# A change to a kernel

A Trainium2 kernel in raw Bass. Each change is traced through the code before it is run; then its result is given, and at the end why.

## The inputs

The reference program's inputs, by name, type and shape:

~~~text
x: float32 [30000, 128]
src: int32 [30000]
dst: int32 [30000]
node_vec1: float32 [30000, 1]
L0_gnn_W_fc: float32 [128, 128]
L0_gnn_gamma: float32 [128]
L0_gnn_beta: float32 [128]
L1_gnn_W1: float32 [256, 128]
L1_gnn_b1: float32 [128]
L1_gnn_W2: float32 [128, 1]
L1_gnn_b2: float32 [1]
L1_gnn_gamma: float32 [128]
L1_gnn_beta: float32 [128]
~~~

## The kernel

This version passes the check below. Parts that the changes do not touch are left out, as marked.

~~~python
from contextlib import ExitStack
import concourse.bass as bass
from concourse import mybir
F32 = mybir.dt.float32
BF16 = mybir.dt.bfloat16
I32 = mybir.dt.int32
ALU = mybir.AluOpType
ACT = mybir.ActivationFunctionType
P = 128
EPS = 1e-5
N_CONSTS = 12
BN_STEPS = 7
BANK_PAIR = [0, 2, 4, 6, 2]
ACT_NORM_FROM = 3
BIG = 1.6e38
PEELED = 2
ROWS = 125
TPC = 4
CHUNK = ROWS * TPC
ESLOTS = 3
NPART = 120
TPN = 5
NSLOTS = 5
def later(k, n):
    return not isinstance(k, int) or k >= n
def pipeline(eng, count, slots, *stages):
    def step(k, u, i):
        for lag, fn in stages:
            if later(k, lag) and (not isinstance(k, int) or k - lag < count):
                fn(k - lag, (u - lag) % slots, i + (u - lag) // slots)
    for k in range(PEELED * slots):
        step(k, k % slots, k // slots)
    with eng.Fori(PEELED, count // slots) as i:
        for u in range(slots):
            step(i * slots + u, u, i)
    for k in range(count, count + max(lag for lag, _ in stages)):
        step(k, k % slots, k // slots)
def loads_done(i):
    return 16 * (i + 1)
def gnn_two_layers(nc, x, src, dst, snorm, w_fc, gamma0, beta0, w1, b1, w2, b2, gamma1, beta1, out):
    N, D = x.shape
    E = src.shape[0]
    assert N == E and D == P and E % (CHUNK * ESLOTS) == 0
    EC = E // CHUNK
    ET = E // ROWS
    PER_PART = N // NPART
    NCH = PER_PART // TPN
    EROWS = E // NPART
    HALVES = EROWS // ROWS
    assert HALVES == 2 and NCH % NSLOTS == 0 and PER_PART * NPART == N
    keep_dram = nc.dram_tensor("keep_scratch", (E,), BF16, kind="Internal").ap()
    gate_dram = nc.dram_tensor("gate_scratch", (E,), BF16, kind="Internal").ap()
    hout_dram = nc.dram_tensor("hout_scratch", (N, D), F32, kind="Internal").ap()
    x1_dram = nc.dram_tensor("x1_scratch", (N, D), F32, kind="Internal").ap()
    agg_dram = nc.dram_tensor("agg_scratch", (N, D), F32, kind="Internal").ap()
    def node_chunk(table, c):
        return table.rearrange("(p j) f -> p j f", p=NPART)[:, bass.ds(c * TPN, TPN), :]
    with ExitStack() as ctx:
        def sb(name, shape, dt=F32):
            return ctx.enter_context(nc.sbuf_tensor(name, shape, dt))
        def sem(name):
            return ctx.enter_context(nc.semaphore(name))
        def sems(name, n):
            return [sem(f"{name}{i}") for i in range(n)]
        psum = ctx.enter_context(nc.psum_tensor("psum", [P, 8 * 512], F32))
        banks = [psum[:, 512 * i:512 * (i + 1)] for i in range(8)]
        CW = TPN * D
        node_table = sb("node_table", [P, NCH * CW])
        def node_cols(c):
            return node_table[:, bass.ds(c * CW, TPN * NPART)]
        def node_rows(c):
            return node_table[0:NPART, bass.ds(c * CW, CW)].rearrange("p (j f) -> p j f", f=D)
        def node_row(c, j):
            return node_table[0:NPART, bass.ds(c * CW + j * D, D)]
        ARENA = 16400
        arena = sb("arena", [P, ARENA])
        def carve(sizes):
            at, views = 0, []
            for n in sizes:
                views.append(arena[:, at:at + n])
                at += n
            assert at <= ARENA, at
            return views
        SRC, DST, END = range(3)
        idx_all = sb("idx_all", [P, EC + ESLOTS, 3, TPC], I32)
        idx_now = sb("idx_now", [P, ESLOTS, 3, TPC], I32)
        ident = sb("ident", [P, P])
# ... lines 88 to 96 left out
        g1_row = sb("g1_row", [NPART, D])
        be1_row = sb("be1_row", [NPART, D])
        snorm_sb = sb("snorm_sb", [NPART, PER_PART])
        A = carve([EROWS] * 9)
        src_i, dst_i, nxt_i, prv_i = (a[0:NPART].bitcast(I32) for a in A[0:4])
        src_f, dst_f, same_f, end_f = (a[0:NPART] for a in A[4:8])
        bf = A[8][0:NPART].bitcast(BF16)
        keep_b, gate_b = bf[:, 0:EROWS], bf[:, EROWS:2 * EROWS]
        ZER = max(TPN, TPC) * D
        V = carve([TPC * D] * 9 + [CHUNK] * 5 + [CHUNK + 1] * 3 + [CHUNK] * 9 + [CHUNK // 2] * 3 + [ZER])
        rows_s = [v.rearrange("p (t f) -> p t f", f=D) for v in V[0:3]]
        rows_d = [v.rearrange("p (t f) -> p t f", f=D) for v in V[3:6]]
        rows_y = [v.rearrange("p (t f) -> p t f", f=D) for v in V[6:9]]
# ... lines 110 to 112 left out
        den, num, y_t = V[19:22], V[22:25], V[25]
        hid, att_w = V[12], V[13]
        msg = V[17]
        aggT = V[19:22]
        gate_t = [v.bitcast(BF16) for v in V[26:29]]
        zeros = V[29]
        NV = carve([TPN * D] * (4 * NSLOTS) + [PER_PART * 6] + [PER_PART] * 6)
        relu_c, exp_c = ([v[:, 0:TPN * NPART] for v in NV[NSLOTS * i:NSLOTS * (i + 1)]] for i in (1, 2))
        nview = [v[0:NPART].rearrange("p (j f) -> p j f", f=D) for v in NV[0:4 * NSLOTS]]
        nx, nv, ne, no = (nview[NSLOTS * i:NSLOTS * (i + 1)] for i in range(4))
        st1 = NV[20][0:NPART].rearrange("p (j s) -> p j s", s=6)
        m_s, m_d, v_s, v_q, rstd1, mb1 = (v[0:NPART] for v in NV[21:27])
        st0 = sb("st0", [P, 2 * NCH, 6])
        st3 = sb("st3", [NPART, NSLOTS, TPN, 6])
        st2 = sb("st2", [NPART, NSLOTS, TPN, 6])
        mvA, mvB = (sb(n, [NPART, NSLOTS, TPN, 2]) for n in ("mvA", "mvB"))
# ... lines 129 to 139 left out
        gates_stored = sem("gates_stored")
        zeros_ready = sem("zeros_ready")
        hout_zeroed = sem("hout_zeroed")
        agg_zeroed = sem("agg_zeroed")
        block = ctx.enter_context(nc.Block())
        def edge_sems(n):
            return dict(
                gathered=sems(f"gathered{n}_", ESLOTS), gates=sems(f"gates{n}_", ESLOTS),
                scattered=sems(f"scattered{n}_", ESLOTS), staged=sem(f"staged{n}"),
                turned=sem(f"turned{n}"), copied=sem(f"copied{n}"), product=sem(f"product{n}"),
                zs_copied=sem(f"zs_copied{n}"), weight=sem(f"weight{n}"), y_turned=sem(f"y_turned{n}"),
                y_rows=sem(f"y_rows{n}"), y_ready=sem(f"y_ready{n}"), logit=sem(f"logit{n}"))
        L0, L1 = edge_sems(0), edge_sems(1)
        e_ready, carry_ready, gmax_ready, delta_ready = (sem(s) for s in ("e_ready", "carry_ready", "gmax_ready", "delta_ready"))
        act_step, exps_ready, w_ready, den_ready, num_ready = (sem(s) for s in ("act_step", "exps_ready", "w_ready", "den_ready", "num_ready"))
# ... lines 155 to 169 left out
        def _(sp):
            col = lambda v: v.rearrange("(p o) -> p o", o=1)
            loads = [(src_i, src.rearrange("(p j) -> p j", p=NPART)),
# ... lines 173 to 175 left out
                     (g0_col, col(gamma0)), (be0_col, col(beta0)),
                     (g1_row[:, :], gamma1.partition_broadcast(NPART)),
                     (be1_row[:, :], beta1.partition_broadcast(NPART)),
                     (snorm_sb[:, :], snorm.rearrange("(p j) o -> p (j o)", p=NPART))]
            assert len(loads) == N_CONSTS
            for to, fr in loads:
                sp.dma_start(to, fr).then_inc(consts, 16)
            sp.wait_ge(minus_one, 1)
            last = (NPART - 1) * EROWS
            sp.dma_start(nxt_i[0:NPART - 1, :], dst[1:last + 1].rearrange("(p j) -> p j", j=EROWS)).then_inc(shifted, 16)
            sp.dma_start(nxt_i[NPART - 1:NPART, 0:EROWS - 1], dst[last + 1:E].rearrange("(p j) -> p j", p=1)).then_inc(shifted, 16)
            sp.dma_start(prv_i[0:1, 1:EROWS], dst[0:EROWS - 1].rearrange("(p j) -> p j", p=1)).then_inc(shifted, 16)
            sp.dma_start(prv_i[1:NPART, :], dst[EROWS - 1:E - 1].rearrange("(p j) -> p j", j=EROWS)).then_inc(shifted, 16)
            sp.wait_ge(tables, 6)
            sp.dma_start(keep_dram.rearrange("(p j) -> p j", p=NPART), keep_b).then_inc(gates_stored, 16)
            sp.dma_start(gate_dram.rearrange("(p j) -> p j", p=NPART), gate_b).then_inc(gates_stored, 16)
            sp.wait_ge(gates_stored, 32)
            sp.wait_ge(zeros_ready, 1)
            def gate_load(L, table, used, zero=None):
                def step(k, u, i):
                    if later(k, ESLOTS):
                        sp.wait_ge(used, k - ESLOTS + 1)
                    sp.dma_start(gate_t[u][:, 0:CHUNK], table[bass.ds(k * CHUNK, CHUNK)].partition_broadcast(P)).then_inc(L["gates"][u], 16)
                    if zero is not None:
                        sp.dma_start(zero[bass.ds(k * CHUNK, CHUNK), :].rearrange("(p t) f -> p t f", t=TPN),
                                     zeros[0:CHUNK // TPN, 0:CW].rearrange("p (t f) -> p t f", f=D)).then_inc(agg_zeroed, 16)
                return step
            pipeline(sp, EC, ESLOTS, (0, gate_load(L0, gate_dram, gmax_ready, agg_dram)))
            for u in range(ESLOTS):
                sp.wait_ge(L0["scattered"][u], 16 * TPC * (EC // ESLOTS))
            def hout_load(c, u, i):
                if later(c, NSLOTS):
                    sp.wait_ge(scaled, c - NSLOTS + 1)
                sp.dma_start(nx[u], node_chunk(hout_dram, c)).then_inc(hout_loaded[u], 16)
            pipeline(sp, NCH, NSLOTS, (0, hout_load))
            def x_load(c, u, i):
# ... lines 212 to 216 left out
            with sp.Fori(0, NCH) as c:
                sp.wait_ge(norm_dve, c + 1)
                sp.wait_ge(norm_act, c + 1)
                sp.dma_start(node_chunk(x1_dram, c), node_rows(c)).then_inc(x1_stored, 16)
            pipeline(sp, EC, ESLOTS, (0, gate_load(L1, keep_dram, L1["y_ready"])))
            for u in range(ESLOTS):
                sp.wait_ge(L1["scattered"][u], 16 * TPC * (EC // ESLOTS))
            def agg_load(c, u, i):
                if later(c, NSLOTS):
                    sp.wait_ge(n2["normA"], c - NSLOTS + 1)
                sp.dma_start(nx[u], node_chunk(agg_dram, c)).then_inc(agg_loaded[u], 16)
# ... lines 228 to 234 left out
        def _(pool):
            pool.memset(nxt_i, -1)
            pool.memset(prv_i, -1).then_inc(minus_one, 1)
            pool.memset(zeros, 0.0).then_inc(zeros_ready, 1)
            pool.memset(ident[:, :], 0.0).then_inc(ident_zero, 1)
            pool.wait_ge(ident_zero, 1)
            pool.affine_select(out=ident[:, :], in_=ident[:, :], compare_op=ALU.not_equal, fill=1.0, base=0,
                               pattern=[[-1, P]], channel_multiplier=1).then_inc(ident_ready, 1)
            def gather(L, table, k, u, i):
                if later(k, ESLOTS):
                    pool.wait_ge(L["turned"], k - ESLOTS + 1)
                    pool.nop(nofuse=True)
                if later(k, 2 * ESLOTS):
                    pool.wait_ge(L["scattered"][u], (i - 1) * 16 * TPC)
                pool.tensor_copy(idx_now[0:ROWS, u, :, :],
                                 idx_all[0:ROWS, bass.ds(k, 1), :, :].rearrange("r o n t -> r (o n) t")).then_inc(L["staged"], 1)
                pool.wait_ge(L["staged"], k + 1)
                pool.nop(nofuse=True)
                for t in range(TPC):
                    for n, rows in ((SRC, rows_s), (DST, rows_d)):
                        pool.indirect_dma_start(
                            out=rows[u][0:ROWS, t, :], out_offset=None, in_=table,
                            in_offset=bass.IndirectOffsetOnAxis(ap=idx_now[0:ROWS, u, n, t:t + 1], axis=0),
                        ).then_inc(L["gathered"][u], 16)
            def scatter(L, table, k, u):
                pool.wait_ge(L["y_rows"], k + 1)
                pool.nop(nofuse=True)
                for t in range(TPC):
                    pool.indirect_dma_start(
                        out=table, out_offset=bass.IndirectOffsetOnAxis(ap=idx_now[0:ROWS, u, END, t:t + 1], axis=0),
                        in_=rows_y[u][0:ROWS, t, :], in_offset=None, bounds_check=N - 1, oob_is_err=False,
                    ).then_inc(L["scattered"][u], 16)
            def edge_pass(L, table, result, zeroed, chunks):
                for k in range(PEELED * ESLOTS):
                    gather(L, table, k, k % ESLOTS, k // ESLOTS)
                    if k == ESLOTS:
                        pool.wait_ge(zeroed, 16 * chunks)
                    if k >= ESLOTS:
                        scatter(L, result, k - ESLOTS, k % ESLOTS)
                with pool.Fori(PEELED, EC // ESLOTS) as i:
                    for u in range(ESLOTS):
                        gather(L, table, i * ESLOTS + u, u, i)
                        scatter(L, result, i * ESLOTS + u - ESLOTS, u)
                for u in range(ESLOTS):
                    pool.wait_ge(L["scattered"][u], (EC // ESLOTS - 1) * 16 * TPC)
                    pool.tensor_copy(idx_now[0:ROWS, u, END, :], idx_all[0:ROWS, EC + u, END, :]).then_inc(L["staged"], 1)
                    pool.wait_ge(L["staged"], EC + u + 1)
                    scatter(L, result, EC - ESLOTS + u, u)
            pool.wait_ge(idx_ready, 3)
            pool.wait_ge(gates_stored, 32)
            edge_pass(L0, x, hout_dram, hout_zeroed, NCH)
            pool.wait_ge(x1_stored, 16 * NCH)
            edge_pass(L1, x1_dram, agg_dram, agg_zeroed, EC)
            def add_rows(c, u, i):
                pool.wait_ge(agg_loaded[u], loads_done(i))
                pool.nop(nofuse=True)
                pool.tensor_tensor(nx[u], nx[u], node_rows(c), ALU.add).then_inc(n2["att"], 1)
                if later(c, NSLOTS):
                    pool.wait_ge(n2["mvB"], c - NSLOTS + 1)
                    pool.nop(nofuse=True)
                pool.tensor_tensor(ne[u], node_rows(c), be1_row[:, :].unsqueeze(1).to_broadcast([NPART, TPN, D]), ALU.add).then_inc(n2["xb"], 1)
            pipeline(pool, NCH, NSLOTS, (0, add_rows))
        @block.tensor
        def _(pe):
# ... lines 299 to 301 left out
            for n, tab in enumerate((src_f, dst_f, end_f)):
                for h in range(HALVES):
                    mm = pe.transpose(banks[n][0:ROWS, h * NPART:(h + 1) * NPART],
                                      tab[:, h * ROWS:(h + 1) * ROWS], ident[0:NPART, 0:NPART])
                mm.then_inc(idx_turned, 1)
            pe.transpose(banks[3][:, 0:P], w_fc_sb[:, :], ident[:, :]).then_inc(idx_turned, 1)
            def turn(L, k, u, i):
                pe.wait_ge(L["gathered"][u], (i + 1) * 32 * TPC)
                if later(k, 1):
                    pe.wait_ge(L["copied"], k)
                for bank, rows in ((0, rows_s), (1, rows_d)):
                    for t in range(TPC):
                        mm = pe.transpose(banks[bank][:, t * ROWS:(t + 1) * ROWS], rows[u][0:ROWS, t, :], ident[0:ROWS, 0:ROWS])
                mm.then_inc(L["turned"], 1)
            def turn_back(L, k, ys):
                pe.wait_ge(L["y_ready"], k + 1)
                if later(k, 1):
                    pe.wait_ge(L["y_rows"], k)
                for t in range(TPC):
                    mm = pe.transpose(banks[4][0:ROWS, t * D:(t + 1) * D], ys[:, t * ROWS:(t + 1) * ROWS], ident[:, :])
                mm.then_inc(L["y_turned"], 1)
            def step0(k, u, i):
                turn(L0, k, u, i)
                pe.wait_ge(L0["copied"], k + 1)
                if later(k, 1):
                    pe.wait_ge(L0["zs_copied"], k)
                    pe.wait_ge(e_ready, k)
                pe.matmul(banks[2][:, 0:CHUNK], w_fcT[:, :], xsT, start=True, stop=True)
                pe.matmul(banks[3][:, 0:CHUNK], w_fcT[:, :], xdT, start=True, stop=True).then_inc(L0["product"], 1)
                if later(k, 1):
                    turn_back(L0, k - 1, y_t)
            pe.wait_ge(idx_ready, 4)
            pipeline(pe, EC, ESLOTS, (0, step0))
            turn_back(L0, EC - 1, y_t)
            def turn_nodes(c, u, i):
                pe.wait_ge(scaled, c + 1)
                if later(c, 2):
                    pe.wait_ge(kept, c - 1)
                pair = BANK_PAIR[u]
                for j in range(TPN):
                    mm = pe.transpose(banks[pair + j // 3][:, (j % 3) * NPART:(j % 3 + 1) * NPART],
                                      nv[u][:, j, :], ident[0:NPART, 0:NPART])
                mm.then_inc(node_turned, 1)
            pe.wait_ge(L0["y_rows"], EC)
            pipeline(pe, NCH, NSLOTS, (0, turn_nodes))
            def turn_elu(c, u, i):
# ... lines 348 to 351 left out
                for j in range(TPN):
                    mm = pe.transpose(psum[0:NPART, pair * 512 + j * D:pair * 512 + (j + 1) * D],
                                      relu_c[u][:, j * NPART:(j + 1) * NPART], ident[:, :])
                mm.then_inc(elu_turned, 1)
            pipeline(pe, NCH, NSLOTS, (0, turn_elu))
            def step1(k, u, i):
                turn(L1, k, u, i)
                pe.wait_ge(L1["copied"], k + 1)
                if later(k, 1):
                    pe.wait_ge(L1["zs_copied"], k)
                pe.matmul(banks[2][:, 0:CHUNK], w1_sb[:, 0, :], xsT, start=True, stop=False)
                pe.matmul(banks[2][:, 0:CHUNK], w1_sb[:, 1, :], xdT, start=False, stop=True).then_inc(L1["product"], 1)
                if later(k, 1):
                    turn_back(L1, k - 1, aggT[(u - 1) % ESLOTS])
                pe.wait_ge(L1["zs_copied"], k + 1)
                if later(k, 1):
                    pe.wait_ge(L1["weight"], k)
                pe.matmul(banks[3][:, 0:CHUNK], w2_wide[:, :], hid, start=True, stop=True).then_inc(L1["logit"], 1)
            pe.wait_ge(s_ready, NCH)
            pipeline(pe, EC, ESLOTS, (0, step1))
            turn_back(L1, EC - 1, aggT[(EC - 1) % ESLOTS])
        @block.scalar
        def _(act):
            act.wait_ge(zeros_ready, 1)
            with act.Fori(0, NCH) as c:
                act.dma_start(node_chunk(hout_dram, c), zeros[0:NPART, 0:CW].rearrange("p (j f) -> p j f", f=D)).then_inc(hout_zeroed, 16)
            def copy_in(L, k, free, lag):
                act.wait_ge(L["turned"], k + 1)
                if later(k, lag):
                    act.wait_ge(free, k + 1 - lag)
                act.copy(xsT, banks[0][:, 0:CHUNK])
                act.copy(xdT, banks[1][:, 0:CHUNK]).then_inc(L["copied"], 1)
            def copy_rows(L, k, u, i):
                act.wait_ge(L["y_turned"], k + 1)
                if later(k, ESLOTS):
                    act.wait_ge(L["scattered"][u], i * 16 * TPC)
                act.copy(rows_y[u][0:ROWS], banks[4][0:ROWS, :].rearrange("p (t f) -> p t f", f=D)).then_inc(L["y_rows"], 1)
            def step0(k, u, i):
                copy_in(L0, k, L0["product"], 1)
                act.wait_ge(L0["product"], k + 1)
                if later(k, 1):
                    act.wait_ge(w_ready, k)
                act.copy(zsT, banks[2][:, 0:CHUNK]).then_inc(L0["zs_copied"], 1)
                if later(k, 1):
                    copy_rows(L0, k - 1, (u - 1) % ESLOTS, i if u else i - 1)
                act.wait_ge(delta_ready, k + 1)
                if later(k, 1):
                    act.wait_ge(num_ready, k)
                act.activation(c_t, delta, ACT.Relu).then_inc(act_step, 1)
                act.activation(ex_t, delta, ACT.Relu, scale=-1.0).then_inc(act_step, 1)
                act.wait_ge(act_step, 2 * k + 2)
                act.activation(c_t, c_t, ACT.Exp, scale=-1.0)
                act.activation(ex_t, ex_t, ACT.Exp, scale=-1.0).then_inc(exps_ready, 1)
            pipeline(act, EC, ESLOTS, (0, step0))
            copy_rows(L0, EC - 1, (EC - 1) % ESLOTS, EC // ESLOTS - 1)
            def keep_cols(c, u, i):
                act.wait_ge(node_turned, c + 1)
                pair = BANK_PAIR[u]
                act.copy(node_table[:, bass.ds(c * CW, 3 * NPART)], banks[pair][:, 0:3 * NPART])
                act.copy(node_table[:, bass.ds(c * CW + 3 * NPART, 2 * NPART)], banks[pair + 1][:, 0:2 * NPART]).then_inc(kept, 1)
            pipeline(act, NCH, NSLOTS, (0, keep_cols))
            act.wait_ge(bn_step, 1)
# ... lines 414 to 431 left out
            def step1(k, u, i):
                copy_in(L1, k, msg_ready, 1)
                act.wait_ge(L1["product"], k + 1)
                if later(k, 1):
                    act.wait_ge(L1["logit"], k)
                act.activation(hid, banks[2][:, 0:CHUNK], ACT.Relu, bias=b1_col).then_inc(L1["zs_copied"], 1)
                if later(k, 1):
                    copy_rows(L1, k - 1, (u - 1) % ESLOTS, i if u else i - 1)
                act.wait_ge(L1["logit"], k + 1)
                if later(k, 1):
                    act.wait_ge(msg_ready, k)
                act.activation(att_w, banks[3][:, 0:CHUNK], ACT.Sigmoid, bias=b2_col).then_inc(L1["weight"], 1)
            act.wait_ge(x1_stored, 16 * NCH)
            pipeline(act, EC, ESLOTS, (0, step1))
            copy_rows(L1, EC - 1, (EC - 1) % ESLOTS, EC // ESLOTS - 1)
            def root(mv, rs, ready, done):
                def stage(c, u, i):
                    act.wait_ge(ready, c + 1)
                    act.activation(rs[:, u, :], mv[:, u, :, 1:2].rearrange("p j o -> p (j o)"), ACT.Sqrt, bias=eps_n[:, :]).then_inc(done, 1)
                return stage
# ... lines 452 to 468 left out
        def _(dve):
# ... lines 470 to 488 left out
                last.then_inc(idx_ready, 1)
            dve.wait_ge(idx_turned, 4)
            dve.tensor_copy(w_fcT[:, :], banks[3][:, 0:P]).then_inc(idx_ready, 1)
            dve.wait_ge(gates_stored, 32)
            dve.wait_ge(idx_ready, 4)
            dve.memset(gmax[0][:, 0:1], -BIG).then_inc(carry_ready, 1)
            def step0(k, u, i):
                dve.wait_ge(L0["zs_copied"], k + 1)
                dve.tensor_tensor(e_t, banks[3][:, 0:CHUNK], zsT, ALU.mult).then_inc(e_ready, 1)
                prev = gmax[(u - 1) % ESLOTS]
                first = not later(k, 1)
                if not first:
                    dve.wait_ge(gmax_ready, k)
                    dve.tensor_copy(gmax[u][:, 0:1], prev[:, CHUNK:CHUNK + 1]).then_inc(carry_ready, 1)
                dve.wait_ge(e_ready, k + 1)
                dve.wait_ge(L0["gates"][u], loads_done(i))
                dve.tensor_tensor_scan(gmax[u][:, 1:CHUNK + 1], e_t, gate_t[u][:, 0:CHUNK],
                                       -BIG if first else prev[:, CHUNK:CHUNK + 1], ALU.max, ALU.min).then_inc(gmax_ready, 1)
                dve.wait_ge(carry_ready, k + 1)
                dve.wait_ge(gmax_ready, k + 1)
                dve.tensor_tensor(delta, e_t, gmax[u][:, 0:CHUNK], ALU.subtract).then_inc(delta_ready, 1)
                dve.wait_ge(exps_ready, k + 1)
                d, dp = den[u], den[(u - 1) % ESLOTS]
                q, qp = num[u], num[(u - 1) % ESLOTS]
                dve.tensor_tensor(e_t, ex_t, zsT, ALU.mult).then_inc(w_ready, 1)
                dve.tensor_tensor_scan(d, c_t, ex_t, 0.0 if first else dp[:, CHUNK - 1:CHUNK], ALU.mult, ALU.add).then_inc(den_ready, 1)
                dve.wait_ge(w_ready, k + 1)
                dve.tensor_tensor_scan(q, c_t, e_t, 0.0 if first else qp[:, CHUNK - 1:CHUNK], ALU.mult, ALU.add).then_inc(num_ready, 1)
                dve.wait_ge(den_ready, k + 1)
                dve.wait_ge(num_ready, k + 1)
                if later(k, 1):
                    dve.wait_ge(L0["y_turned"], k)
                dve.reciprocal(y_t, d).then_inc(rec_ready, 1)
                dve.wait_ge(rec_ready, k + 1)
                dve.tensor_tensor(y_t, q, y_t, ALU.mult).then_inc(L0["y_ready"], 1)
            pipeline(dve, EC, ESLOTS, (0, step0))
            HALF = TPN * NPART // 2
            def stats(c, u, i):
                dve.wait_ge(kept, c + 1)
                for h in range(2):
                    last = dve.bn_stats(st0[:, bass.ds(2 * c + h, 1), :].rearrange("p o s -> p (o s)"),
                                        node_table[:, bass.ds(c * CW + h * HALF, HALF)])
                last.then_inc(stats0, 1)
# ... lines 532 to 585 left out
            def step1(k, u, i):
                dve.wait_ge(L1["weight"], k + 1)
                if later(k, 1):
                    dve.wait_ge(L1["y_ready"], k)
                dve.tensor_tensor(msg, att_w, xsT, ALU.mult).then_inc(msg_ready, 1)
                dve.wait_ge(msg_ready, k + 1)
                dve.wait_ge(L1["gates"][u], loads_done(i))
                if later(k, ESLOTS):
                    dve.wait_ge(L1["y_turned"], k - ESLOTS + 1)
                dve.tensor_tensor_scan(aggT[u], gate_t[u][:, 0:CHUNK], msg,
                                       0.0 if not later(k, 1) else aggT[(u - 1) % ESLOTS][:, CHUNK - 1:CHUNK], ALU.mult, ALU.add).then_inc(L1["y_ready"], 1)
            pipeline(dve, EC, ESLOTS, (0, step1))
            def row_stats(rows, st, mv, c, u, st_sem, mv_sem):
                for j in range(TPN):
                    last = dve.bn_stats(st[:, u, j, :], rows[:, j, :])
# ... lines 601 to 610 left out
                def stage(c, u, i):
                    dve.wait_ge(sd_sem, c + 1)
                    dve.reciprocal(rs[:, u, :], rs[:, u, :]).then_inc(rs_sem, 1)
                    dve.wait_ge(rs_sem, c + 1)
                    dve.scalar_tensor_tensor(out=mb[:, u, :], in0=mv[:, u, :, 0:1].rearrange("p j o -> p (j o)"), scalar=-1.0,
                                             in1=rs[:, u, :], op0=ALU.mult, op1=ALU.mult).then_inc(mb_sem, 1)
# ... lines 617 to 627 left out
_INS = ["x", "src", "dst", "node_vec1", "L0_gnn_W_fc", "L0_gnn_gamma", "L0_gnn_beta", "L1_gnn_W1", "L1_gnn_b1",
        "L1_gnn_W2", "L1_gnn_b2", "L1_gnn_gamma", "L1_gnn_beta"]
def kernel(**inputs):
# ... lines 631 to 636 left out
    for name in _INS:
        a = _np.ascontiguousarray(inputs[name])
        arrays[f"in_{name}"] = a
        args.append(nc.dram_tensor(f"in_{name}", a.shape, _mybir.dt.from_np(a.dtype), kind="ExternalInput").ap())
    out = nc.dram_tensor("out_0", inputs["x"].shape, _mybir.dt.float32, kind="ExternalOutput").ap()
# ... lines 642 to 645 left out
~~~

## The check

Each version is built for the chip and then run in the instruction-level simulator with its race detector on. The run must end, and the outputs must be finite and agree with the reference within bounds. A version can fail by a data race, a semaphore race, a deadlock, NaN or inf, wrong values, a read of memory that it has not written, or a refusal by the build. The simulator fills memory that was never written with NaN and refuses most reads of bytes that still belong to an earlier tile.

## Change 1, to the kernel above

~~~diff
--- before.py
+++ after.py
@@ -10,6 +10,7 @@
 EPS = 1e-5
 N_CONSTS = 12
 BN_STEPS = 7
+X_PARTS = 5
 BANK_PAIR = [0, 2, 4, 6, 2]
 ACT_NORM_FROM = 3
 BIG = 1.6e38
@@ -20,6 +21,8 @@
 ESLOTS = 3
 NPART = 120
 TPN = 5
+WINDOW = 4
+WARM = 6
 NSLOTS = 5
 def later(k, n):
     return not isinstance(k, int) or k >= n
@@ -47,14 +50,17 @@
     NCH = PER_PART // TPN
     EROWS = E // NPART
     HALVES = EROWS // ROWS
+    assert PER_PART == HALVES * ROWS
     assert HALVES == 2 and NCH % NSLOTS == 0 and PER_PART * NPART == N
     keep_dram = nc.dram_tensor("keep_scratch", (E,), BF16, kind="Internal").ap()
     gate_dram = nc.dram_tensor("gate_scratch", (E,), BF16, kind="Internal").ap()
     hout_dram = nc.dram_tensor("hout_scratch", (N, D), F32, kind="Internal").ap()
     x1_dram = nc.dram_tensor("x1_scratch", (N, D), F32, kind="Internal").ap()
     agg_dram = nc.dram_tensor("agg_scratch", (N, D), F32, kind="Internal").ap()
+    rel_dram = nc.dram_tensor("rel_scratch", (E,), F32, kind="Internal").ap()
+    first_dram = nc.dram_tensor("first_scratch", (ET,), I32, kind="Internal").ap()
     def node_chunk(table, c):
-        return table.rearrange("(p j) f -> p j f", p=NPART)[:, bass.ds(c * TPN, TPN), :]
+        return table[bass.ds(c * TPN * NPART, TPN * NPART), :].rearrange("(j p) f -> p j f", p=NPART)
     with ExitStack() as ctx:
         def sb(name, shape, dt=F32):
             return ctx.enter_context(nc.sbuf_tensor(name, shape, dt))
@@ -72,7 +78,7 @@
             return node_table[0:NPART, bass.ds(c * CW, CW)].rearrange("p (j f) -> p j f", f=D)
         def node_row(c, j):
             return node_table[0:NPART, bass.ds(c * CW + j * D, D)]
-        ARENA = 16400
+        ARENA = 18100
         arena = sb("arena", [P, ARENA])
         def carve(sizes):
             at, views = 0, []
@@ -97,13 +103,23 @@
         g1_row = sb("g1_row", [NPART, D])
         be1_row = sb("be1_row", [NPART, D])
         snorm_sb = sb("snorm_sb", [NPART, PER_PART])
-        A = carve([EROWS] * 9)
+        first_row = sb("first_row", [1, ET], I32)
+        flag = sb("flag", [1, 1], I32)
+        flag_f = sb("flag_f", [1, 1])
+        win_i = sb("win_i", [NPART, WINDOW], I32)
+        win_f = sb("win_f", [NPART, WINDOW])
+        tcol = [sb(f"tcol{i}", [NPART, HALVES]) for i in range(7)]
+        tcol_i = [sb(f"tcol_i{i}", [NPART, HALVES], I32) for i in range(2)]
+        rel_max = sb("rel_max", [NPART, 1])
+        A = carve([EROWS] * 11)
+        snorm_in = A[10][0:ROWS, 0:HALVES * NPART].rearrange("p (h q) -> p h q", h=HALVES)
+        rel_f = A[9][0:NPART]
         src_i, dst_i, nxt_i, prv_i = (a[0:NPART].bitcast(I32) for a in A[0:4])
         src_f, dst_f, same_f, end_f = (a[0:NPART] for a in A[4:8])
         bf = A[8][0:NPART].bitcast(BF16)
         keep_b, gate_b = bf[:, 0:EROWS], bf[:, EROWS:2 * EROWS]
         ZER = max(TPN, TPC) * D
-        V = carve([TPC * D] * 9 + [CHUNK] * 5 + [CHUNK + 1] * 3 + [CHUNK] * 9 + [CHUNK // 2] * 3 + [ZER])
+        V = carve([TPC * D] * 9 + [CHUNK] * 5 + [CHUNK + 1] * 3 + [CHUNK] * 9 + [CHUNK // 2] * 3 + [ZER] + [CHUNK] * ESLOTS + [WINDOW * CHUNK])
         rows_s = [v.rearrange("p (t f) -> p t f", f=D) for v in V[0:3]]
         rows_d = [v.rearrange("p (t f) -> p t f", f=D) for v in V[3:6]]
         rows_y = [v.rearrange("p (t f) -> p t f", f=D) for v in V[6:9]]
@@ -116,13 +132,15 @@
         aggT = V[19:22]
         gate_t = [v.bitcast(BF16) for v in V[26:29]]
         zeros = V[29]
-        NV = carve([TPN * D] * (4 * NSLOTS) + [PER_PART * 6] + [PER_PART] * 6)
+        rel_t = [v[0:NPART] for v in V[30:33]]
+        onehot = V[33][0:NPART].rearrange("p (w e) -> p w e", w=WINDOW)
+        NV = carve([TPN * D] * (4 * NSLOTS) + [PER_PART * 6] + [PER_PART] * 6 + [2 * NCH * 6])
         relu_c, exp_c = ([v[:, 0:TPN * NPART] for v in NV[NSLOTS * i:NSLOTS * (i + 1)]] for i in (1, 2))
         nview = [v[0:NPART].rearrange("p (j f) -> p j f", f=D) for v in NV[0:4 * NSLOTS]]
         nx, nv, ne, no = (nview[NSLOTS * i:NSLOTS * (i + 1)] for i in range(4))
+        st0 = NV[27].rearrange("p (c s) -> p c s", s=6)
         st1 = NV[20][0:NPART].rearrange("p (j s) -> p j s", s=6)
         m_s, m_d, v_s, v_q, rstd1, mb1 = (v[0:NPART] for v in NV[21:27])
-        st0 = sb("st0", [P, 2 * NCH, 6])
         st3 = sb("st3", [NPART, NSLOTS, TPN, 6])
         st2 = sb("st2", [NPART, NSLOTS, TPN, 6])
         mvA, mvB = (sb(n, [NPART, NSLOTS, TPN, 2]) for n in ("mvA", "mvB"))
@@ -141,14 +159,32 @@
         zeros_ready = sem("zeros_ready")
         hout_zeroed = sem("hout_zeroed")
         agg_zeroed = sem("agg_zeroed")
+        first_step = sem("first_step")
+        rel_ready = sem("rel_ready")
+        first_stored = sem("first_stored")
+        first_ready = sem("first_ready")
+        max_turned = sem("max_turned")
+        flag_step = sem("flag_step")
+        win_ready = sem("win_ready")
+        snorm_ready = sem("snorm_ready")
+        x_resident = sem("x_resident")
         block = ctx.enter_context(nc.Block())
+        def by_width(eng, edge_pass):
+            is_narrow = eng.value_load(flag[0:1, 0:1], min_val=0, max_val=1)
+            with eng.If(is_narrow == 1):
+                edge_pass(True)
+            with eng.Else():
+                edge_pass(False)
+        def gathers_dst(L, k, narrow):
+            return not narrow or (L is L0 and isinstance(k, int) and k < WARM)
         def edge_sems(n):
             return dict(
                 gathered=sems(f"gathered{n}_", ESLOTS), gates=sems(f"gates{n}_", ESLOTS),
                 scattered=sems(f"scattered{n}_", ESLOTS), staged=sem(f"staged{n}"),
                 turned=sem(f"turned{n}"), copied=sem(f"copied{n}"), product=sem(f"product{n}"),
                 zs_copied=sem(f"zs_copied{n}"), weight=sem(f"weight{n}"), y_turned=sem(f"y_turned{n}"),
-                y_rows=sem(f"y_rows{n}"), y_ready=sem(f"y_ready{n}"), logit=sem(f"logit{n}"))
+                y_rows=sem(f"y_rows{n}"), y_ready=sem(f"y_ready{n}"), logit=sem(f"logit{n}"),
+                rel=sems(f"rel{n}_", ESLOTS), onehot=sem(f"onehot{n}"), expanded=sem(f"expanded{n}"), expanded_rows=sem(f"expanded_rows{n}"))
         L0, L1 = edge_sems(0), edge_sems(1)
         e_ready, carry_ready, gmax_ready, delta_ready = (sem(s) for s in ("e_ready", "carry_ready", "gmax_ready", "delta_ready"))
         act_step, exps_ready, w_ready, den_ready, num_ready = (sem(s) for s in ("act_step", "exps_ready", "w_ready", "den_ready", "num_ready"))
@@ -176,7 +212,7 @@
                      (g0_col, col(gamma0)), (be0_col, col(beta0)),
                      (g1_row[:, :], gamma1.partition_broadcast(NPART)),
                      (be1_row[:, :], beta1.partition_broadcast(NPART)),
-                     (snorm_sb[:, :], snorm.rearrange("(p j) o -> p (j o)", p=NPART))]
+                     (snorm_in[:, :, :], snorm.rearrange("(q h p) o -> q h (p o)", h=HALVES, p=NPART))]
             assert len(loads) == N_CONSTS
             for to, fr in loads:
                 sp.dma_start(to, fr).then_inc(consts, 16)
@@ -186,21 +222,37 @@
             sp.dma_start(nxt_i[NPART - 1:NPART, 0:EROWS - 1], dst[last + 1:E].rearrange("(p j) -> p j", p=1)).then_inc(shifted, 16)
             sp.dma_start(prv_i[0:1, 1:EROWS], dst[0:EROWS - 1].rearrange("(p j) -> p j", p=1)).then_inc(shifted, 16)
             sp.dma_start(prv_i[1:NPART, :], dst[EROWS - 1:E - 1].rearrange("(p j) -> p j", j=EROWS)).then_inc(shifted, 16)
+            for c in range(X_PARTS):
+                w = PER_PART // X_PARTS
+                sp.dma_start(node_table[0:NPART, c * w * D:(c + 1) * w * D].rearrange("p (t f) -> p t f", f=D),
+                             x[c * w * NPART:(c + 1) * w * NPART, :].rearrange("(t p) f -> p t f", p=NPART)).then_inc(x_resident, 16)
             sp.wait_ge(tables, 6)
             sp.dma_start(keep_dram.rearrange("(p j) -> p j", p=NPART), keep_b).then_inc(gates_stored, 16)
             sp.dma_start(gate_dram.rearrange("(p j) -> p j", p=NPART), gate_b).then_inc(gates_stored, 16)
-            sp.wait_ge(gates_stored, 32)
+            sp.wait_ge(rel_ready, 2)
+            sp.dma_start(rel_dram.rearrange("(p j) -> p j", p=NPART), rel_f).then_inc(gates_stored, 16)
+            sp.dma_start(first_dram.rearrange("(q h) -> q h", h=HALVES), tcol_i[1][:, :]).then_inc(first_stored, 16)
+            sp.wait_ge(first_stored, 16)
+            sp.dma_start(first_row[:, :], first_dram.rearrange("(o t) -> o t", o=1)).then_inc(first_ready, 16)
+            sp.wait_ge(gates_stored, 48)
             sp.wait_ge(zeros_ready, 1)
-            def gate_load(L, table, used, zero=None):
+            def gate_load(L, table, used, zero, narrow):
                 def step(k, u, i):
                     if later(k, ESLOTS):
                         sp.wait_ge(used, k - ESLOTS + 1)
+                        sp.nop(nofuse=True)
                     sp.dma_start(gate_t[u][:, 0:CHUNK], table[bass.ds(k * CHUNK, CHUNK)].partition_broadcast(P)).then_inc(L["gates"][u], 16)
+                    if narrow:
+                        if later(k, ESLOTS):
+                            sp.wait_ge(L["onehot"], k - ESLOTS + 1)
+                            sp.nop(nofuse=True)
+                        sp.dma_start(rel_t[u], rel_dram[bass.ds(k * CHUNK, CHUNK)].partition_broadcast(NPART)).then_inc(L["rel"][u], 16)
                     if zero is not None:
                         sp.dma_start(zero[bass.ds(k * CHUNK, CHUNK), :].rearrange("(p t) f -> p t f", t=TPN),
                                      zeros[0:CHUNK // TPN, 0:CW].rearrange("p (t f) -> p t f", f=D)).then_inc(agg_zeroed, 16)
                 return step
-            pipeline(sp, EC, ESLOTS, (0, gate_load(L0, gate_dram, gmax_ready, agg_dram)))
+            sp.wait_ge(flag_step, 2)
+            by_width(sp, lambda narrow: pipeline(sp, EC, ESLOTS, (0, gate_load(L0, gate_dram, gmax_ready, agg_dram, narrow))))
             for u in range(ESLOTS):
                 sp.wait_ge(L0["scattered"][u], 16 * TPC * (EC // ESLOTS))
             def hout_load(c, u, i):
@@ -218,7 +270,7 @@
                 sp.wait_ge(norm_dve, c + 1)
                 sp.wait_ge(norm_act, c + 1)
                 sp.dma_start(node_chunk(x1_dram, c), node_rows(c)).then_inc(x1_stored, 16)
-            pipeline(sp, EC, ESLOTS, (0, gate_load(L1, keep_dram, L1["y_ready"])))
+            by_width(sp, lambda narrow: pipeline(sp, EC, ESLOTS, (0, gate_load(L1, keep_dram, L1["y_ready"], None, narrow))))
             for u in range(ESLOTS):
                 sp.wait_ge(L1["scattered"][u], 16 * TPC * (EC // ESLOTS))
             def agg_load(c, u, i):
@@ -240,7 +292,8 @@
             pool.wait_ge(ident_zero, 1)
             pool.affine_select(out=ident[:, :], in_=ident[:, :], compare_op=ALU.not_equal, fill=1.0, base=0,
                                pattern=[[-1, P]], channel_multiplier=1).then_inc(ident_ready, 1)
-            def gather(L, table, k, u, i):
+            pool.iota(win_i[:, :], pattern=[[NPART, WINDOW]], base=0, channel_multiplier=1).then_inc(win_ready, 1)
+            def gather(L, table, k, u, i, narrow):
                 if later(k, ESLOTS):
                     pool.wait_ge(L["turned"], k - ESLOTS + 1)
                     pool.nop(nofuse=True)
@@ -250,8 +303,9 @@
                                  idx_all[0:ROWS, bass.ds(k, 1), :, :].rearrange("r o n t -> r (o n) t")).then_inc(L["staged"], 1)
                 pool.wait_ge(L["staged"], k + 1)
                 pool.nop(nofuse=True)
+                ends = [(SRC, rows_s)] + [(DST, rows_d)] * gathers_dst(L, k, narrow)
                 for t in range(TPC):
-                    for n, rows in ((SRC, rows_s), (DST, rows_d)):
+                    for n, rows in ends:
                         pool.indirect_dma_start(
                             out=rows[u][0:ROWS, t, :], out_offset=None, in_=table,
                             in_offset=bass.IndirectOffsetOnAxis(ap=idx_now[0:ROWS, u, n, t:t + 1], axis=0),
@@ -264,16 +318,16 @@
                         out=table, out_offset=bass.IndirectOffsetOnAxis(ap=idx_now[0:ROWS, u, END, t:t + 1], axis=0),
                         in_=rows_y[u][0:ROWS, t, :], in_offset=None, bounds_check=N - 1, oob_is_err=False,
                     ).then_inc(L["scattered"][u], 16)
-            def edge_pass(L, table, result, zeroed, chunks):
+            def edge_pass(L, table, result, zeroed, chunks, narrow):
                 for k in range(PEELED * ESLOTS):
-                    gather(L, table, k, k % ESLOTS, k // ESLOTS)
+                    gather(L, table, k, k % ESLOTS, k // ESLOTS, narrow)
                     if k == ESLOTS:
                         pool.wait_ge(zeroed, 16 * chunks)
                     if k >= ESLOTS:
                         scatter(L, result, k - ESLOTS, k % ESLOTS)
                 with pool.Fori(PEELED, EC // ESLOTS) as i:
                     for u in range(ESLOTS):
-                        gather(L, table, i * ESLOTS + u, u, i)
+                        gather(L, table, i * ESLOTS + u, u, i, narrow)
                         scatter(L, result, i * ESLOTS + u - ESLOTS, u)
                 for u in range(ESLOTS):
                     pool.wait_ge(L["scattered"][u], (EC // ESLOTS - 1) * 16 * TPC)
@@ -281,10 +335,12 @@
                     pool.wait_ge(L["staged"], EC + u + 1)
                     scatter(L, result, EC - ESLOTS + u, u)
             pool.wait_ge(idx_ready, 3)
-            pool.wait_ge(gates_stored, 32)
-            edge_pass(L0, x, hout_dram, hout_zeroed, NCH)
+            pool.wait_ge(gates_stored, 48)
+            pool.wait_ge(max_turned, 2)
+            pool.wait_ge(flag_step, 2)
+            by_width(pool, lambda narrow: edge_pass(L0, x, hout_dram, hout_zeroed, NCH, narrow))
             pool.wait_ge(x1_stored, 16 * NCH)
-            edge_pass(L1, x1_dram, agg_dram, agg_zeroed, EC)
+            by_width(pool, lambda narrow: edge_pass(L1, x1_dram, agg_dram, agg_zeroed, EC, narrow))
             def add_rows(c, u, i):
                 pool.wait_ge(agg_loaded[u], loads_done(i))
                 pool.nop(nofuse=True)
@@ -305,8 +361,36 @@
                                       tab[:, h * ROWS:(h + 1) * ROWS], ident[0:NPART, 0:NPART])
                 mm.then_inc(idx_turned, 1)
             pe.transpose(banks[3][:, 0:P], w_fc_sb[:, :], ident[:, :]).then_inc(idx_turned, 1)
-            def turn(L, k, u, i):
-                pe.wait_ge(L["gathered"][u], (i + 1) * 32 * TPC)
+            pe.wait_ge(rel_ready, 3)
+            pe.transpose(banks[4][0:1, 0:NPART], rel_max[:, :], ident[0:NPART, 0:NPART]).then_inc(max_turned, 1)
+            for h in range(HALVES):
+                mm = pe.transpose(banks[5][0:NPART, h * ROWS:(h + 1) * ROWS], snorm_in[:, h, :], ident[0:ROWS, 0:ROWS])
+            mm.then_inc(max_turned, 1)
+            def expand(L, narrow):
+                def stage(k, u, i):
+                    if gathers_dst(L, k, narrow):
+                        if narrow:
+                            if k == WARM - 1:
+                                pe.wait_ge(x_resident, 16 * X_PARTS)
+                            pe.nop(nofuse=True).then_inc(L["expanded"], 1)
+                        return
+                    pe.wait_ge(L["onehot"], k + 1)
+                    if later(k, 1):
+                        pe.wait_ge(L["expanded_rows"], k)
+                    for t in range(TPC):
+                        first = pe.value_load(first_row[0:1, bass.ds(k * TPC + t, 1)], min_val=0, max_val=PER_PART - WINDOW)
+                        for w in range(WINDOW):
+                            mm = pe.matmul(banks[5][0:ROWS, t * D:(t + 1) * D], onehot[:, w, t * ROWS:(t + 1) * ROWS],
+                                           node_table[0:NPART, bass.ds((first + w) * D, D)], start=(w == 0), stop=(w == WINDOW - 1))
+                    mm.then_inc(L["expanded"], 1)
+                return stage
+            def turn(L, k, u, i, narrow):
+                if gathers_dst(L, k, narrow):
+                    pe.wait_ge(L["gathered"][u], (i + 1) * 32 * TPC)
+                else:
+                    warm = WARM // ESLOTS if L is L0 else 0
+                    pe.wait_ge(L["gathered"][u], (i + 1 + warm) * 16 * TPC)
+                    pe.wait_ge(L["expanded_rows"], k + 1)
                 if later(k, 1):
                     pe.wait_ge(L["copied"], k)
                 for bank, rows in ((0, rows_s), (1, rows_d)):
@@ -320,8 +404,8 @@
                 for t in range(TPC):
                     mm = pe.transpose(banks[4][0:ROWS, t * D:(t + 1) * D], ys[:, t * ROWS:(t + 1) * ROWS], ident[:, :])
                 mm.then_inc(L["y_turned"], 1)
-            def step0(k, u, i):
-                turn(L0, k, u, i)
+            def step0(k, u, i, narrow):
+                turn(L0, k, u, i, narrow)
                 pe.wait_ge(L0["copied"], k + 1)
                 if later(k, 1):
                     pe.wait_ge(L0["zs_copied"], k)
@@ -331,8 +415,12 @@
                 if later(k, 1):
                     turn_back(L0, k - 1, y_t)
             pe.wait_ge(idx_ready, 4)
-            pipeline(pe, EC, ESLOTS, (0, step0))
-            turn_back(L0, EC - 1, y_t)
+            def edge_pass0(narrow):
+                pipeline(pe, EC, ESLOTS, (0, expand(L0, narrow)), (1, lambda k, u, i: step0(k, u, i, narrow)))
+                turn_back(L0, EC - 1, y_t)
+            pe.wait_ge(flag_step, 2)
+            pe.wait_ge(first_ready, 16)
+            by_width(pe, edge_pass0)
             def turn_nodes(c, u, i):
                 pe.wait_ge(scaled, c + 1)
                 if later(c, 2):
@@ -354,8 +442,8 @@
                                       relu_c[u][:, j * NPART:(j + 1) * NPART], ident[:, :])
                 mm.then_inc(elu_turned, 1)
             pipeline(pe, NCH, NSLOTS, (0, turn_elu))
-            def step1(k, u, i):
-                turn(L1, k, u, i)
+            def step1(k, u, i, narrow):
+                turn(L1, k, u, i, narrow)
                 pe.wait_ge(L1["copied"], k + 1)
                 if later(k, 1):
                     pe.wait_ge(L1["zs_copied"], k)
@@ -368,13 +456,27 @@
                     pe.wait_ge(L1["weight"], k)
                 pe.matmul(banks[3][:, 0:CHUNK], w2_wide[:, :], hid, start=True, stop=True).then_inc(L1["logit"], 1)
             pe.wait_ge(s_ready, NCH)
-            pipeline(pe, EC, ESLOTS, (0, step1))
-            turn_back(L1, EC - 1, aggT[(EC - 1) % ESLOTS])
+            def edge_pass1(narrow):
+                pipeline(pe, EC, ESLOTS, (0, expand(L1, narrow)), (1, lambda k, u, i: step1(k, u, i, narrow)))
+                turn_back(L1, EC - 1, aggT[(EC - 1) % ESLOTS])
+            by_width(pe, edge_pass1)
         @block.scalar
         def _(act):
             act.wait_ge(zeros_ready, 1)
             with act.Fori(0, NCH) as c:
                 act.dma_start(node_chunk(hout_dram, c), zeros[0:NPART, 0:CW].rearrange("p (j f) -> p j f", f=D)).then_inc(hout_zeroed, 16)
+            def copy_expanded(L, narrow):
+                def stage(k, u, i):
+                    if not narrow:
+                        return
+                    if gathers_dst(L, k, narrow):
+                        act.nop(nofuse=True).then_inc(L["expanded_rows"], 1)
+                        return
+                    act.wait_ge(L["expanded"], k + 1)
+                    if later(k, ESLOTS):
+                        act.wait_ge(L["turned"], k - ESLOTS + 1)
+                    act.copy(rows_d[u][0:ROWS], banks[5][0:ROWS, :].rearrange("p (t f) -> p t f", f=D)).then_inc(L["expanded_rows"], 1)
+                return stage
             def copy_in(L, k, free, lag):
                 act.wait_ge(L["turned"], k + 1)
                 if later(k, lag):
@@ -402,8 +504,12 @@
                 act.wait_ge(act_step, 2 * k + 2)
                 act.activation(c_t, c_t, ACT.Exp, scale=-1.0)
                 act.activation(ex_t, ex_t, ACT.Exp, scale=-1.0).then_inc(exps_ready, 1)
-            pipeline(act, EC, ESLOTS, (0, step0))
-            copy_rows(L0, EC - 1, (EC - 1) % ESLOTS, EC // ESLOTS - 1)
+            def edge_pass0(narrow):
+                pipeline(act, EC, ESLOTS, (0, copy_expanded(L0, narrow)), (1, step0))
+                copy_rows(L0, EC - 1, (EC - 1) % ESLOTS, EC // ESLOTS - 1)
+            act.wait_ge(flag_step, 2)
+            by_width(act, edge_pass0)
+            act.wait_ge(x_resident, 16 * X_PARTS)
             def keep_cols(c, u, i):
                 act.wait_ge(node_turned, c + 1)
                 pair = BANK_PAIR[u]
@@ -442,8 +548,10 @@
                     act.wait_ge(msg_ready, k)
                 act.activation(att_w, banks[3][:, 0:CHUNK], ACT.Sigmoid, bias=b2_col).then_inc(L1["weight"], 1)
             act.wait_ge(x1_stored, 16 * NCH)
-            pipeline(act, EC, ESLOTS, (0, step1))
-            copy_rows(L1, EC - 1, (EC - 1) % ESLOTS, EC // ESLOTS - 1)
+            def edge_pass1(narrow):
+                pipeline(act, EC, ESLOTS, (0, copy_expanded(L1, narrow)), (1, step1))
+                copy_rows(L1, EC - 1, (EC - 1) % ESLOTS, EC // ESLOTS - 1)
+            by_width(act, edge_pass1)
             def root(mv, rs, ready, done):
                 def stage(c, u, i):
                     act.wait_ge(ready, c + 1)
@@ -489,9 +597,54 @@
                 last.then_inc(idx_ready, 1)
             dve.wait_ge(idx_turned, 4)
             dve.tensor_copy(w_fcT[:, :], banks[3][:, 0:P]).then_inc(idx_ready, 1)
-            dve.wait_ge(gates_stored, 32)
+            d0 = dst_f[:, 0:EROWS:ROWS]
+            quot, quot_f, rest, low, high, first_f, first_node = (t[:, :] for t in tcol)
+            def link(ins, n):
+                ins.then_inc(first_step, 1)
+                dve.wait_ge(first_step, n)
+            link(dve.tensor_scalar(quot, d0, 1.0 / NPART, 0.5 / NPART - 0.5, ALU.mult, ALU.add), 1)
+            link(dve.tensor_copy(tcol_i[0][:, :], quot), 2)
+            link(dve.tensor_copy(quot_f, tcol_i[0][:, :]), 3)
+            link(dve.scalar_tensor_tensor(out=rest, in0=quot_f, scalar=-float(NPART), in1=d0, op0=ALU.mult, op1=ALU.add), 4)
+            link(dve.tensor_scalar(low, rest, 0.0, None, ALU.is_lt), 5)
+            link(dve.tensor_scalar(high, rest, float(NPART), None, ALU.is_ge), 6)
+            link(dve.tensor_tensor(first_f, quot_f, low, ALU.subtract), 7)
+            link(dve.tensor_tensor(first_f, first_f, high, ALU.add), 8)
+            link(dve.tensor_scalar(first_f, first_f, float(PER_PART - WINDOW), None, ALU.min), 9)
+            dve.tensor_copy(tcol_i[1][:, :], first_f).then_inc(rel_ready, 1)
+            link(dve.tensor_scalar(first_node, first_f, float(NPART), None, ALU.mult), 10)
+            dve.tensor_tensor(rel_f.rearrange("p (h r) -> p h r", h=HALVES), dst_f.rearrange("p (h r) -> p h r", h=HALVES),
+                              first_node.unsqueeze(2).to_broadcast([NPART, HALVES, ROWS]), ALU.subtract).then_inc(rel_ready, 1)
+            dve.wait_ge(rel_ready, 2)
+            dve.tensor_reduce(rel_max[:, :], rel_f, mybir.AxisListType.X, ALU.max).then_inc(rel_ready, 1)
+            dve.wait_ge(win_ready, 1)
+            dve.tensor_copy(win_f[:, :], win_i[:, :]).then_inc(rel_ready, 1)
+            dve.wait_ge(max_turned, 1)
+            dve.tensor_reduce(flag_f[:, :], banks[4][0:1, 0:NPART], mybir.AxisListType.X, ALU.max).then_inc(flag_step, 1)
+            dve.wait_ge(flag_step, 1)
+            dve.tensor_scalar(flag[:, :], flag_f[:, :], float(WINDOW * NPART), None, ALU.is_lt).then_inc(flag_step, 1)
+            dve.wait_ge(max_turned, 2)
+            dve.tensor_copy(snorm_sb[:, :].rearrange("p (q h) -> p h q", h=HALVES),
+                            banks[5][0:NPART, 0:PER_PART].rearrange("p (h q) -> p h q", h=HALVES)).then_inc(snorm_ready, 1)
+            dve.wait_ge(rel_ready, 4)
+            dve.wait_ge(snorm_ready, 1)
+            dve.wait_ge(flag_step, 2)
+            dve.wait_ge(gates_stored, 48)
             dve.wait_ge(idx_ready, 4)
             dve.memset(gmax[0][:, 0:1], -BIG).then_inc(carry_ready, 1)
+            def make_onehot(L, narrow):
+                def stage(k, u, i):
+                    if not narrow:
+                        return
+                    dve.wait_ge(L["rel"][u], loads_done(i))
+                    if gathers_dst(L, k, narrow):
+                        dve.nop(nofuse=True).then_inc(L["onehot"], 1)
+                        return
+                    if later(k, 1):
+                        dve.wait_ge(L["expanded"], k)
+                    dve.tensor_tensor(onehot, rel_t[u].unsqueeze(1).to_broadcast([NPART, WINDOW, CHUNK]),
+                                      win_f[:, :].unsqueeze(2).to_broadcast([NPART, WINDOW, CHUNK]), ALU.is_equal).then_inc(L["onehot"], 1)
+                return stage
             def step0(k, u, i):
                 dve.wait_ge(L0["zs_copied"], k + 1)
                 dve.tensor_tensor(e_t, banks[3][:, 0:CHUNK], zsT, ALU.mult).then_inc(e_ready, 1)
@@ -521,7 +674,7 @@
                 dve.reciprocal(y_t, d).then_inc(rec_ready, 1)
                 dve.wait_ge(rec_ready, k + 1)
                 dve.tensor_tensor(y_t, q, y_t, ALU.mult).then_inc(L0["y_ready"], 1)
-            pipeline(dve, EC, ESLOTS, (0, step0))
+            by_width(dve, lambda narrow: pipeline(dve, EC, ESLOTS, (0, make_onehot(L0, narrow)), (1, step0)))
             HALF = TPN * NPART // 2
             def stats(c, u, i):
                 dve.wait_ge(kept, c + 1)
@@ -594,7 +747,7 @@
                     dve.wait_ge(L1["y_turned"], k - ESLOTS + 1)
                 dve.tensor_tensor_scan(aggT[u], gate_t[u][:, 0:CHUNK], msg,
                                        0.0 if not later(k, 1) else aggT[(u - 1) % ESLOTS][:, CHUNK - 1:CHUNK], ALU.mult, ALU.add).then_inc(L1["y_ready"], 1)
-            pipeline(dve, EC, ESLOTS, (0, step1))
+            by_width(dve, lambda narrow: pipeline(dve, EC, ESLOTS, (0, make_onehot(L1, narrow)), (1, step1)))
             def row_stats(rows, st, mv, c, u, st_sem, mv_sem):
                 for j in range(TPN):
                     last = dve.bn_stats(st[:, u, j, :], rows[:, j, :])
~~~

### Trace

1. Hunks in order.
- Constants X_PARTS=5, WINDOW=4, WARM=6; `assert PER_PART == HALVES * ROWS`.
- rel_dram, first_dram; node_chunk now maps node (t, p) = t*120+p.
- ARENA 18100; small tensors; A gains rel_f and snorm_in; V gains rel_t and onehot; NV gains st0.
- New semaphores, by_width, gathers_dst.
- SP: snorm_in load, x into node_table, rel/first stores, rel_t loads.
- Pool: iota, fewer DST gathers.
- PE: transposes to banks 4 and 5, expand into bank 5, edge steps at lag 1.
- ACT: copy_expanded from bank 5. DVE: tile starts, flag, snorm copy, make_onehot.

2. Sizes. HALVES=2 gives EROWS=250, so E=N=30000, PER_PART=250, NCH=50, EC=60, ET=240. The assert holds. A is 11*250=2750 words. V is 4608+2500+1503+4500+750+640+1500+2000=18001. NV is 12800+1500+1500+600=16400. All are at or under 18100.

3. SBUF. node_table takes 128000 B, the arena 72400, idx_all 63*12*4=3024, idx_now 144, ident 512, g1/be1 1024, snorm_sb 1000, first_row 960, st2/st3 1200, mvA/mvB 400, and the remaining new tensors about 116 before padding. That is 208780 B. The Trainium skill puts usable space at about 208 KiB, 212992 B, leaving about 4.2 KB for lines 88–96 and 129–139, which are left out. The named weights w_fc_sb, w_fcT, w1_sb and w2_wide would take 2560 B at their visible widths. The total cannot be closed; nothing printed exceeds the limit.

4. Does a gather overwrite the new A views? rel_f is words 2250–2500 and snorm_in 2500–2750, both inside rows_d (1536–3072). rel_f is read by its store, tensor_reduce and nothing else. Pool waits gates_stored 48, covering the store. It waits max_turned 2, which follows PE's rel_ready 3 (the reduce) and both snorm transposes. Those waits cover all readers.

5. Tile starts. quot = d/120 + 0.5/120 - 0.5, then an int copy, then low/high correction: floor either way the conversion rounds by one. It is capped at 246, so windows 246..249 stay within 250 columns. Tile q*2+h is stored in that order in first_dram, and first_row is indexed by k*4+t. Each dependent DVE operation has a link wait. rel_ready counts: int copy 1, rel_f 2, max 3, win_f 4, matching SP's 2, PE's 3, DVE's 4.

6. Values of the expansion. win_f[p,w]=120w+p; onehot is 1 where rel equals that. x is loaded with `"(t p) f -> p t f"`, five parts of 50 columns, so column first+w, partition p is node (first+w)*120+p. This agrees. In layer 1 node_rows(c) is column 5c+j, and node_chunk stores that same order. A rel of 480 or more clears flag and takes the wide path. A negative rel needs unsorted dst; the END and segment scan structure relies on grouped dst, and no printed line changes that input.

7. snorm. Node (q h p) becomes snorm_in[q,h,p]; transposed to bank 5 [120, 125] per half; copied to column q*2+h. That is t of the new node order. scale_rows is left out, but its column c*5+j would match.

8. Lag at the peel boundary. In the Fori first trip k=6, the lag-1 stage has symbolic chunk 5, so gathers_dst returns False although Pool gathered both ends for chunk 5. Does turn wait for the right number? u=2, i=2+(-1)//3=1; wait is (1+1+2)*64=256. Slot 2 received chunks 2 and 5 at 128 each: 256. Chunk 6: u=0, i=2, wait 320 = 256+64. Chunk 59: i=19, wait 22*64=1408 = 256+18*64. expanded_rows for chunk 5 needs 6, given by six ACT nops. The formula fits the whole range.

9. The final trip k=60 skips lag 0 because 60<60 is false, and runs chunk 59 with u=2, i=19. copy_rows at the first symbolic trip handles chunk 4 and waits scattered[1]>=64, exactly chunk 1's scatter. Correct.

10. Deadlock in L0, middle trip k. PE expand(k) needs onehot k+1 and expanded_rows k. DVE reaches make_onehot(k) after step(k-2), whose inputs PE and ACT supplied in trip k-1; it needs expanded k from PE trip k-1. ACT copy_expanded(k) needs that expand and turned k-2. PE then turns k-1, needing expanded_rows k from the previous trip. turn_back(k-2) needs y_ready k-1, given in DVE trip k-1. SP's rel load k needs gmax_ready and onehot k-2. Pool gather k needs turned k-2, and its scatter k-3 needs y_rows k-2, issued by ACT in trip k-1. Every wait points backwards.

11. L1 likewise: turn_back(k-2) needs y_ready k-1; hid's copy needs logit of the earlier chunk. gathered waits are 64 per round with warm=0, and no DST gather is issued. k=0 starts once rel[0] and onehot are in. No cycle.

12. Reuse of onehot and rel_t. Chunk k's onehot waits expanded >= k, so PE has finished chunk k-1. rel_t[u] at load k waits onehot >= k-2, chunk k-3's reader. The nops for chunks 0–5 come after `dve.wait_ge(L["rel"][u], ...)`, so successive DMA writes are ordered too. A nop is no completion signal for compute that its engine has neither waited for nor drained, but in the warm chunks nothing computed stands behind it.

13. Bank 5. Each of four column groups runs w=0..3 with start at w=0 before the next begins; the skill's rule that first_mm clears bits over the whole bank touches only finished groups. ACT's copy is fenced by expanded, and the next expand by expanded_rows k. DVE's snorm read precedes the first onehot through its snorm_ready wait, so chunk 6 cannot collide. Bank 4 is read before flag_step 2, which PE awaits.

14. node_table. PE waits x_resident 80 at k=5, ACT before keep_cols; keep_cols follows node_turned, behind the matmuls in PE order. In L1 the onehot chain goes back to SP, which waited norm_dve and norm_act to 50, so expand sees finished rows.

15. st0 at words 15800–16400 lies on rel_t[2] and onehot. stats writes after kept >= 1, behind PE's last expand, and DVE waited chunk 59's rel. L1's rel loads overlay rstd1, mb1 and st0 after SP's norm waits. stats_a, norm_a and norm_b are left out. rows_d written by ACT in L1 k=0 sits behind the same chain.

16. Operands. PE reads SBUF and writes PSUM; the [120,125] by [120,128] matmul fits 512 columns. Pool touches no PSUM. flag is read on every engine after flag_step 2; first_row after first_ready 16.

17. Weighing. No printed fault survives. The riskiest new access is PE's dynamic read of node_table with onehot, closed by `pe.wait_ge(L["onehot"], k + 1)` together with x_resident or SP's norm waits. Remaining doubt is SBUF space in unseen lines and builder handling of value_load in branches. The forecast is a pass.

Verdict before the run: it passes the check (chance of passing: 77 in 100).

### Result

The version passed the check.

## Why change 1 passed

A near version failed with a semaphore race:

~~~text
SemaphoreRace: The program ends on core 0 but no engine of the core is ordered after these semaphore increments. Wait for each on core 0 before the program ends (a plain Pool drain also waits for Pool's own DMAs):
  semaphore $116 first_ready: SP (I-81) (incremented it to 16)
~~~

From that version to this one:

~~~diff
--- before.py
+++ after.py
@@ -420,4 +420,5 @@
                 turn_back(L0, EC - 1, y_t)
             pe.wait_ge(flag_step, 2)
+            pe.wait_ge(first_ready, 16)
             by_width(pe, edge_pass0)
             def turn_nodes(c, u, i):
~~~

The table of tile starts makes a round trip through DRAM: SP stores `tcol_i[1]`, waits `first_stored`, then loads `first_row` with `.then_inc(first_ready, 16)`. Its only printed reader is PE's `pe.value_load(first_row[0:1, bass.ds(k * TPC + t, 1)], ...)`, which selects the columns of `node_table`.

`pe.wait_ge(flag_step, 2)` orders PE after DVE's flag and says nothing of SP's load. SP's own `sp.wait_ge(gates_stored, 48)` counts three other stores. One line therefore closes the chain: `pe.wait_ge(first_ready, 16)`, placed before `by_width`, so both branches inherit it. It cannot block, since SP's load depends only on `minus_one`, `tables`, `rel_ready` and its own DMAs, and PE's inputs to these come earlier in PE's order.

The near version lacks exactly that line. Its message names `first_ready`, incremented to 16 by SP, with no engine ordered after it at the end of the program. The rule, that before the end some engine must be ordered after a DMA's increment like this one, comes from the message. The message does not report a race on PE's read of the starts.

On a chip. No chip run of this version is shown, and a pass in the simulator leaves that open.

The trace in hindsight. The forecast was right. Step 16 decided the near version's point, in one clause: "first_row after first_ready 16". It treated the wait only as cover for the read and did not ask whether the load's increment has a waiter at the end; step 17 named another access as the riskiest.

Recounted: V is 18001 words, the listed SBUF 208780 B, chunk 5's wait 256 and chunk 59's 1408.

Step 15's list is short: `rel_t` also overlays `m_d`, `v_s`, `v_q` and the end of `m_s`, under the same norm waits.

Steps 3, 7, 14 and 15 rested partly on left-out lines. The result settles the space left in SBUF and the builder's handling of `value_load` inside branches.

To carry over. When a change adds a DMA that fills a small table for register loads, find what orders the reading engine after it, such as a wait on that DMA's own semaphore ahead of any branch. A wait on a sibling flag whose engine is not itself ordered after the DMA does not order it, and the checker also refuses a DMA's increment that no engine is ordered after at the end.
